# A change to a kernel

A Trainium2 kernel in raw Bass. Each change is traced through the code before it is run; then its result is given, and at the end why.

## The inputs

The reference program's inputs, by name, type and shape:

~~~text
x: float32 [32, 128, 256]
ctx_1024: float32 [32, 128, 256]
fside_BxSxS2_0: float32 [32, 128, 128]
mask_BxS2_ff1: float32 [32, 128]
L0_attn_Wq: float32 [256, 256]
L0_attn_Wk: float32 [256, 256]
L0_attn_Wv: float32 [256, 256]
L0_attn_Wo: float32 [256, 256]
L0_xattn_Wq: float32 [256, 256]
L0_xattn_bq: float32 [256]
L0_xattn_Wk: float32 [256, 256]
L0_xattn_bk: float32 [256]
L0_xattn_Wv: float32 [256, 256]
L0_xattn_bv: float32 [256]
L0_xattn_Wo: float32 [256, 256]
L0_xattn_bo: float32 [256]
L0_ffn_w_gate: float32 [1024, 256]
L0_ffn_w_up: float32 [1024, 256]
L0_ffn_w_down: float32 [256, 1024]
~~~

## The kernel

This version passes the check below. Parts that the changes do not touch are left out, as marked.

~~~python
from contextlib import ExitStack
import numpy as np
import concourse.bass as bass
from concourse import mybir
F32 = mybir.dt.float32
F32R = mybir.dt.float32r
F16 = mybir.dt.float16
BF16 = mybir.dt.bfloat16
ALU = mybir.AluOpType
ACT = mybir.ActivationFunctionType
AXX = mybir.AxisListType.X
P = 128
B, T, D = 32, 128, 256
H, DH = 16, 16
KT = D // P
INNER = 1024
IT = INNER // P
HG = 4
NG = H // HG
VW = DH + 1
SLOTS = 4
PART_OF_SLOT = {"q": (0, 0, 1, 1), "k": (0, 1, 0, 1)}
EPS = 1e-5
SCALE = DH ** -0.5
NEG = -1e30
MAGIC = 1.5 * 2.0 ** 23
QMAX = 127.0
GB = 4
NGRP = B // GB
LOOP_FIRST, LOOP_LAST = 1, B // 4 - 1
# ... lines 31 to 33 left out
    def n(self, k=0, times=1):
        return self.i * (4 * times) + (self.u + k) * times
    def half(self, k, times):
        return self.i * (2 * times) + (self.u + k) // 2 * times
    def par(self, k=0):
        return (self.u + k) % 2
    def pair_par(self, k=0):
        return (self.u + k) // 2 % 2
    def has(self, k):
        return not isinstance(self.i, int) or 0 <= 4 * self.i + self.u + k < B
def over_units(eng, unit, drain):
    for u in range(4 * LOOP_FIRST):
        unit(Unit(u // 4, u % 4))
    with eng.Fori(LOOP_FIRST, LOOP_LAST) as i:
        for u in range(4):
            unit(Unit(i, u))
    for n in range(4 * LOOP_LAST, B + drain):
        unit(Unit(n // 4, n % 4))
def wait(eng, sem, value):
    if not isinstance(value, int) or value > 0:
        eng.wait_ge(sem, value)
# ... lines 55 to 63 left out
def setup_block(nc, m, a):
    with ExitStack() as ctx:
        def sb(name, shape, dt):
            return ctx.enter_context(nc.sbuf_tensor(name, shape, dt))
        def sem(name):
            return ctx.enter_context(nc.semaphore(name))
# ... lines 70 to 76 left out
        ones_set, sizes_done, sums_done = sem("ones_set"), sem("sizes_done"), sem("sums_done")
        step, act_step = sem("setup_step"), sem("setup_act")
# ... lines 79 to 94 left out
        def _(sp):
            for n in ("gate", "up", "down"):
                sp.dma_start(raw[n][:, :].rearrange("p (k n) -> p k n", n=a[n].shape[1]),
                             a[n].rearrange("(k p) n -> p k n", p=P)).then_inc(ffn_loaded, 16)
        @block.scalar
        def _(act):
# ... lines 101 to 104 left out
            nc.scalar.copy(m.ident_bf[:, :], consts[:, 0:P]).then_inc(act_step, 1)
            nc.scalar.copy(m.causal[:, :, :], consts[:, P:3 * P].rearrange("p (s t) -> p s t", s=2)).then_inc(act_step, 1)
            nc.scalar.copy(m.head_rows[:, :, :], sel_raw[:, :].rearrange("p (h t) -> p h t", t=P)).then_inc(act_step, 1)
            act.wait_ge(act_step, 4)
        @block.gpsimd
        def _(pool):
            nc.gpsimd.memset(ones[:, :], 1.0).then_inc(ones_set, 1)
            nc.gpsimd.memset(m.minus_half[:, :], -0.5).then_inc(ones_set, 1)
            nc.gpsimd.memset(m.eps_col[:, :], EPS).then_inc(ones_set, 1)
            pool.wait_ge(ones_set, 3)
        @block.tensor
        def _(pe):
            pe.wait_ge(ones_set, 1)
            pe.wait_ge(sizes_done, 3)
            nc.tensor.matmul(m.bank[0][:, 0:3], ones[:, :], sizes[:, :], start=True, stop=True).then_inc(sums_done, 1)
# ... lines 120 to 150 left out
def projection_block(nc, m, a):
    with ExitStack() as ctx:
        def sb(name, shape, dt):
            return ctx.enter_context(nc.sbuf_tensor(name, shape, dt))
        def sem(name):
            return ctx.enter_context(nc.semaphore(name))
        TOK = GB * T
# ... lines 158 to 162 left out
        part = {n: [sb(f"{n}_parts{j}", [P, 2, KT, TOK], F16) for j in range(2)] for n in ("q1", "k1", "k2")}
# ... lines 164 to 171 left out
        t_ps, ht_ready = sem("t_ps"), sem("ht_ready")
# ... lines 173 to 178 left out
        STORES = 8 * 16
# ... lines 180 to 209 left out
            def unit(i, v, _):
                if not isinstance(i, int) or i < NGRP // 2 - 1:
                    sp.wait_ge(k2_ps, i * 4 + 2 * v + 2)
                    load(i + 1, v)
                store(i, v)
# ... lines 215 to 351 left out
            def rsqrt(i, v):
                j = i * 2 + v
                pool.wait_ge(ve_ready, j + 1)
                nc.gpsimd.tensor_tensor(rstd[:, :], ve[:, :], m.minus_half[:, :], ALU.pow).then_inc(rs_ready, 1)
# ... lines 356 to 370 left out
def attention_block(nc, m, a, cross):
    tag = "x" if cross else "s"
    qn, kn, vn, wo = ("q2", "k2", "v2", "wo2") if cross else ("q1", "k1", "v1", "wo1")
    DRAIN = 4 if cross else 2
    LN = 7 if cross else 2
    with ExitStack() as ctx:
        def sb(name, shape, dt):
            return ctx.enter_context(nc.sbuf_tensor(f"{tag}_{name}", shape, dt))
        def sem(name):
            return ctx.enter_context(nc.semaphore(f"{tag}_{name}"))
        s_bank, st_bank = m.bank[0:2], m.bank[2:4]
        y_bank, g_bank, u_bank, w_bank = m.bank[4:8]
        w_bf = w_bank[:, :].bitcast(BF16)
        mt_bf = (s_bank[0] if cross else u_bank)[:, :].bitcast(BF16)
        qs = [sb(f"q_stack{j}", [SLOTS * DH, H, 2 * T], F16) for j in range(2)]
        ks = [sb(f"k_stack{j}", [SLOTS * DH, H, 2 * T], F16) for j in range(2)]
        v = [sb(f"v{j}", [P, H, 2, VW], F16) for j in range(2)]
# ... lines 388 to 390 left out
        p_hi = sb("p_hi", [P, H, T], F16)
        p_lo = sb("p_lo", [P, H, T], F16)
        p_full = [sb(f"p_full{j}", [P, HG, T], F32) for j in range(2)]
        l_safe = sb("l_safe", [P, H], F32)
        l_inv = sb("l_inv", [P, H], F32)
        y = sb("y", [P, D], F32)
        y_t = sb("y_t", [P, KT, T], F32)
        stats = sb("stats", [P, 6], F32)
        mv = sb("mv", [P, 2], F32)
        ve = sb("ve", [P, 1], F32)
# ... lines 401 to 404 left out
        s_ready, max_done, nm_step, nm_ready = sem("s_ready"), sem("max_done"), sem("nm_step"), sem("nm_ready")
        mt_ps, mt_ready, st_ready, exp_done, pl_done = (
            sem("mt_ps"), sem("mt_ready"), sem("st_ready"), sem("exp_done"), sem("pl_done"))
        pv_done, y_step, y_ready, yt_ps, yt_ready, wo_done = (
            sem("pv_done"), sem("y_step"), sem("y_ready"), sem("yt_ps"), sem("yt_ready"), sem("wo_done"))
        pool_step = sem("pool_step")
        x_step, ve_ready, rs_ready, h_ready, ht_ps, ht_ready = (
            sem("x_step"), sem("ve_ready"), sem("rs_ready"), sem("h_ready"), sem("ht_ps"), sem("ht_ready"))
# ... lines 413 to 416 left out
            pos_full = sb("pos_full", [P, T], F32)
# ... lines 418 to 426 left out
            hq = sb("hq", [P, D], BF16)
# ... lines 428 to 431 left out
            cq = sb("cq", [P, INNER], BF16)
            cq_t = sb("cq_t", [P, IT, T], BF16)
# ... lines 434 to 440 left out
                sem("cr_ready"), sem("cq_ready"), sem("ct_ps"), sem("ct_ready"), sem("d_ps"), sem("out_ready"), sem("out_done"))
# ... lines 442 to 449 left out
        def _(sp):
# ... lines 451 to 461 left out
            def unit(t):
# ... lines 463 to 476 left out
                    for s in range(2):
                        sp.dma_start(m.scratch["q2"][s, :, bass.ts(t.half(-4, 1), 2 * T)].rearrange("(k p) t -> p k t", p=P),
                                     q_part[t.pair_par(-4)][:, s, :, :]).then_inc(q_stored[t.pair_par(-4)], 16)
                if cross and t.has(-4):
                    sp.wait_ge(out_ready, t.n(-3))
                    sp.dma_start(a["out"][t.n(-4)], m.x[:, t.n(-4), :]).then_inc(out_done, 16)
            if not cross:
                for j in range(2):
                    sp.sem_inc(q_stored[j], 32)
# ... lines 486 to 502 left out
        def _(pe):
# ... lines 504 to 552 left out
            def turn_max(t, k):
                pe.wait_ge(nm_ready, t.n(k + 1))
                nc.tensor.transpose(mt_bf[0:2 * H, 0:T], nm[:, :, :].rearrange("p s h -> p (s h)"),
                                    m.ident_bf[:, :]).then_inc(mt_ps, 1)
# ... lines 557 to 569 left out
                    last.then_inc(pv_done, 1)
            def turn_y(t):
                pe.wait_ge(y_ready, t.n(0))
                if t.has(-2):
                    pe.wait_ge(ht_ready, t.n(-1))
                for k in range(KT):
                    last = nc.tensor.transpose(w_bank[:, k * T:(k + 1) * T], y[:, k * P:(k + 1) * P], m.ident[:, :])
                last.then_inc(yt_ps, 1)
            def project(t):
                pe.wait_ge(yt_ready, t.n(0))
                for k in range(KT):
                    last = nc.tensor.matmul(w_bank[:, D:2 * D], y_t[:, k, :], m.wt[wo][:, k, :],
                                            start=(k == 0), stop=(k == KT - 1))
                last.then_inc(wo_done, 1)
            def turn_h(t):
                pe.wait_ge(h_ready, t.n(-1))
                if cross and t.has(-4):
                    pe.wait_ge(ct_ready, t.n(-3))
                for k in range(KT):
                    if cross:
                        last = nc.tensor.transpose(w_bf[:, k * T:(k + 1) * T], hq[:, k * P:(k + 1) * P], m.ident_bf[:, :])
                    else:
                        last = nc.tensor.transpose(w_bank[:, k * T:(k + 1) * T], h[:, k * P:(k + 1) * P], m.ident[:, :])
                last.then_inc(ht_ps, 1)
# ... lines 594 to 612 left out
            def turn_c(t):
                pe.wait_ge(cq_ready, t.n(-3))
                if t.has(-2):
                    pe.wait_ge(x_step, t.n(-2, LN) + 1)
                elif t.has(-3):
                    pe.wait_ge(ht_ready, t.n(-2))
                for j in range(IT):
                    last = nc.tensor.transpose(w_bf[:, j * T:(j + 1) * T], cq[:, j * P:(j + 1) * P], m.ident_bf[:, :])
                last.then_inc(ct_ps, 1)
            def down(t):
                pe.wait_ge(ct_ready, t.n(-3))
                if t.has(1):
                    pe.wait_ge(max_done, t.n(2, NG))
# ... lines 626 to 628 left out
                    last = nc.tensor.matmul(s_bank[1][:, 0:D], cq_t[:, j, :], m.ternary["down"][:, j, :],
                                            start=(j == 0), stop=(j == IT - 1))
                last.then_inc(d_ps, 1)
            def unit(t):
                nxt, cur, prev = t.has(1), t.has(0), t.has(-1)
                if nxt:
                    scores(t, 1, 0)
                if cur:
                    turned_scores(t, 0)
                if prev:
                    weighted_values(t, -1, 3)
                if cross and t.has(-3):
                    gate_up(t, 0)
                if nxt:
                    scores(t, 1, 1)
                if cur:
                    turned_scores(t, 1)
                if cross and t.has(-4):
                    turn_c(t)
                if nxt:
                    scores(t, 1, 2)
                if cross and t.has(-3):
                    gate_up(t, 1)
                if t.has(-2) and not cross:
                    turn_h(t)
                if nxt:
                    scores(t, 1, 3)
                if cur:
                    turned_scores(t, 2)
                    weighted_values(t, 0, 0)
                if t.has(-2) and cross:
                    turn_h(t)
                if prev and not cross:
                    turn_y(t)
                if cur:
                    turned_scores(t, 3)
                if nxt:
                    turn_max(t, 1)
                if cur:
                    weighted_values(t, 0, 1)
                if prev and cross:
                    turn_y(t)
                if cur:
                    weighted_values(t, 0, 2)
                if cross and t.has(-4):
                    down(t)
                if prev:
                    project(t)
                if not cross and t.u % 2 and t.has(-3):
                    cross_queries(t)
            if cross:
                pe.wait_ge(ident_ready, 1)
            first = Unit(0, -1)
            for g in range(NG):
                scores(first, 1, g)
            turn_max(first, 1)
            over_units(pe, unit, DRAIN)
        @block.scalar
        def _(act):
            def maxima(t, k):
                act.wait_ge(mt_ps, t.n(k + 1))
                nc.scalar.copy(nm_t[:, :], mt_bf[0:2 * H, 0:T]).then_inc(mt_ready, 1)
# ... lines 691 to 695 left out
                nc.scalar.activation(p_full[g % 2][:, :, :], bank, ACT.Exp).then_inc(exp_done, 1)
            def turned_rows(t):
                act.wait_ge(ht_ps, t.n(-1))
                rows = w_bf if cross else w_bank
                half = t.par(-2) * T
                dst = hq_t[:, :, :] if cross else h_t[t.pair_par(-2)][:, :, half:half + T]
                nc.scalar.copy(dst, rows[:, 0:D].rearrange("p (k t) -> p k t", t=T)).then_inc(ht_ready, 1)
            def turned_y(t):
                act.wait_ge(yt_ps, t.n(0))
                nc.scalar.copy(y_t[:, :, :], w_bank[:, 0:D].rearrange("p (k t) -> p k t", t=T)).then_inc(yt_ready, 1)
            def gate_tanh(t, j):
                if j == 0:
                    act.wait_ge(gs_ready, t.n(-2))
                act.wait_ge(gu_ps, t.n(-3, 2) + j + 1)
                nc.scalar.activation(tanh[:, :], g_bank[:, :], ACT.Tanh,
                                     scale=gate_scale[t.par(-3)][:, :]).then_inc(th_done, 1)
            def unit(t):
                nxt, cur, prev = t.has(1), t.has(0), t.has(-1)
                if cross and t.has(-4):
                    act.wait_ge(cr_ready, t.n(-3))
                    nc.scalar.activation(cq[:, :], c[:, :], ACT.Copy, bias=-MAGIC).then_inc(cq_ready, 1)
                if cur:
                    exps(t, 0)
                if cross and t.has(-3):
                    gate_tanh(t, 0)
                if cur:
                    exps(t, 1)
                if cross and t.has(-4):
                    act.wait_ge(ct_ps, t.n(-3))
                    nc.scalar.copy(cq_t[:, :, :], w_bf[:, :].rearrange("p (j t) -> p j t", t=T)).then_inc(ct_ready, 1)
                if cross and t.has(-3):
                    gate_tanh(t, 1)
                if t.has(-2) and not cross:
                    turned_rows(t)
                if cur:
                    exps(t, 2)
                if t.has(-2) and cross:
                    turned_rows(t)
                if prev and not cross:
                    turned_y(t)
                if nxt:
                    maxima(t, 1)
                if cur:
                    exps(t, 3)
                if prev and cross:
                    turned_y(t)
                if not cross and t.u % 2 and t.has(-3):
                    act.wait_ge(q_full_ready, t.half(-1, 1))
                    act.wait_ge(q_stored[t.pair_par(-3)], stored_count(t))
                    nc.scalar.copy(q_part[t.pair_par(-3)][:, 0, :, :], q_full[:, :, :]).then_inc(q_hi, 1)
            def stored_count(t):
                return t.i * 32 + (t.u - 3) // 4 * 32 + 32
            maxima(Unit(0, -1), 1)
            over_units(act, unit, DRAIN)
        @block.vector
        def _(dve):
            def row_max(t, k, g):
# ... lines 753 to 758 left out
            def split_max(t, k):
                dve.wait_ge(max_done, t.n(k + 1, NG))
                nc.vector.tensor_copy(nm[:, 0, :], neg_max[:, :]).then_inc(nm_step, 1)
            def split_rest(t, k):
                dve.wait_ge(nm_step, t.n(k + 1))
                nc.vector.tensor_tensor(nm[:, 1, :], neg_max[:, :], nm[:, 0, :], ALU.subtract).then_inc(nm_ready, 1)
# ... lines 765 to 771 left out
            def normalise(t):
                dve.wait_ge(y_step, t.n(-1, 2) + 2)
                nc.vector.tensor_tensor(heads(y[:, :]), yv[:, :, 0:DH],
                                        l_inv[:, :].unsqueeze(2).to_broadcast([P, H, DH]), ALU.mult).then_inc(y_ready, 1)
# ... lines 776 to 787 left out
            def row_moments():
                nc.vector.bn_aggr(mv[:, :], stats[:, :]).then_inc(ve_ready, 1)
            def next_rows(t):
                dve.wait_ge(rs_ready, t.n(-1))
                ins = nc.vector.tensor_scalar(h[:, :], m.x[:, t.n(-2), :], mv[:, 0:1], rstd[:, :], ALU.subtract, ALU.mult)
                ins.then_inc(x_step if cross else h_ready, 1)
            def row_sizes(t):
                dve.wait_ge(x_step, t.n(-2, LN) + 3)
                nc.vector.tensor_reduce(act_scale[:, :], h[:, :], AXX, ALU.max, apply_absolute_value=True).then_inc(x_step, 1)
            def row_ranges(t):
                dve.wait_ge(x_step, t.n(-2, LN) + 4)
                nc.vector.tensor_scalar(amax[:, :], act_scale[:, :], 1e-5, None, ALU.max).then_inc(x_step, 1)
# ... lines 800 to 805 left out
            def scaled_rows(t):
                dve.wait_ge(x_step, t.n(-2, LN) + 6)
                nc.vector.tensor_scalar(h_round[:, :], h[:, :], act_scale[:, :], QMAX, ALU.mult, ALU.mult).then_inc(x_step, 1)
            def rounded_rows(t):
                dve.wait_ge(x_step, t.n(-2, LN) + 7)
                nc.vector.tensor_scalar(hq[:, :], h_round[:, :], MAGIC, MAGIC, ALU.add, ALU.subtract).then_inc(h_ready, 1)
# ... lines 812 to 818 left out
            def product_size(t):
                dve.wait_ge(c_done, t.n(-2, 2))
                nc.vector.tensor_reduce(cmax[:, 0:1], c[:, :], AXX, ALU.max,
                                        apply_absolute_value=True).then_inc(q_step, 1)
            def product_range(t):
                dve.wait_ge(q_step, t.n(-3, 5) + 1)
                nc.vector.tensor_scalar(cmax[:, 1:2], cmax[:, 0:1], prod_scale[t.par(-3)][:, :], 1e-5, ALU.mult,
                                        ALU.max).then_inc(q_step, 1)
            def product_inverse(t):
                dve.wait_ge(q_step, t.n(-3, 5) + 2)
                nc.vector.reciprocal(cmax[:, 2:3], cmax[:, 1:2]).then_inc(q_step, 1)
# ... lines 830 to 835 left out
            def round_product(t):
                dve.wait_ge(q_step, t.n(-3, 5) + 5)
                cc = c[:, :]
                nc.vector.tensor_scalar(cc, cc, cmax[:, 3:4], MAGIC, ALU.mult, ALU.add).then_inc(cr_ready, 1)
            def output(t):
                x = m.x[:, t.n(-4), :]
                dve.wait_ge(d_ps, t.n(-3))
                nc.vector.scalar_tensor_tensor(out=x, in0=s_bank[1][:, 0:D], scalar=down_scale[t.par(-4)][:, :], in1=x,
                                               op0=ALU.mult, op1=ALU.add).then_inc(out_ready, 1)
            def side_turned(t, k):
                par = t.par(k)
                dve.wait_ge(rawt_in[par], t.half(k, 16) + 16)
                wait(dve, post_ready, t.n(k))
                link(dve, nc.vector.tensor_scalar(pos_full[:, :], raw_t[par][:, :], m.key_col[:, bass.ds(t.n(k), 1)], None,
                                                  ALU.add), post_step, t.n(k + 1))
                wait(dve, st_ready, t.n(k - 1, NG))
                nc.vector.tensor_copy(pos_hi[par][:, :], pos_full[:, :]).then_inc(post_mid, 1)
            def unit(t):
                nxt, prev, post = t.has(1), t.has(-1), t.has(-2)
                ffn, quant = cross and t.has(-3), cross and post
                if post:
                    dve.wait_ge(x_step, t.n(-2, LN) + 1)
                if nxt:
# ... lines 859 to 868 left out
                    row_moments()
                if prev:
                    normalise(t)
                if ffn:
                    gated_product(t, 0)
                if nxt:
                    row_max(t, 1, 1)
                if post:
                    next_rows(t)
                if nxt:
                    row_max(t, 1, 2)
                if quant:
                    row_sizes(t)
                if ffn:
                    gated_product(t, 1)
                if quant:
                    row_ranges(t)
                if nxt:
                    row_max(t, 1, 3)
                if quant:
                    row_scales(t)
                if nxt:
                    split_max(t, 1)
                if quant:
                    scaled_rows(t)
                if nxt:
                    split_rest(t, 1)
                if quant:
                    rounded_rows(t)
                if ffn:
                    product_size(t)
                if cross and nxt:
                    side_turned(t, 1)
                if ffn:
                    product_range(t)
                    product_inverse(t)
                if cross and t.has(-4):
                    output(t)
                if ffn:
                    product_factors(t)
                if prev:
                    residual(t)
                if ffn:
                    round_product(t)
                if not cross and t.u % 2 and t.has(-3):
                    dve.wait_ge(q_ps, t.half(-1, 1))
                    wait(dve, q_lo, t.half(-3, 1))
                    for mt in range(KT):
                        ins = nc.vector.tensor_scalar(q_full[:, mt, :], g_bank[:, mt * 2 * T:(mt + 1) * 2 * T],
                                                      m.bias_q[:, mt:mt + 1], SCALE, ALU.add, ALU.mult)
                    ins.then_inc(q_full_ready, 1)
            first = Unit(0, -1)
            if cross:
                nc.vector.tensor_copy(ident_r[:, :], m.ident[:, :]).then_inc(ident_ready, 1)
                side_turned(first, 1)
            for g in range(NG):
                row_max(first, 1, g)
            split_max(first, 1)
            split_rest(first, 1)
            over_units(dve, unit, DRAIN)
        @block.gpsimd
        def _(pool):
            def side_rows(t, k):
                par = t.par(k)
                pool.wait_ge(rawn_in[par], t.half(k, 16) + 16)
                wait(pool, s_ready, t.n(k - 1, NG))
                nc.gpsimd.tensor_tensor(pos_n[par][:, :], raw_n[par][:, :], m.key_neg[:, bass.ts(t.n(k), T)],
                                        ALU.add).then_inc(posn_ready, 1)
            def side_rest(t, k):
                pool.wait_ge(post_mid, t.n(k + 1))
                nc.gpsimd.tensor_tensor(pos_lo[t.par(k)][:, :], pos_full[:, :], pos_hi[t.par(k)][:, :].bitcast(F32),
                                        ALU.subtract).then_inc(post_ready, 1)
            def add_bias(b):
                nc.gpsimd.tensor_tensor(m.x[:, b, :], m.x[:, b, :], m.bias_o[:, :], ALU.add).then_inc(bo_ready, 1)
            def rsqrt(t):
                pool.wait_ge(ve_ready, t.n(-1))
                nc.gpsimd.tensor_tensor(ve[:, :], mv[:, 1:2], m.eps_col[:, :], ALU.add).then_inc(pool_step, 1)
                pool.wait_ge(pool_step, t.n(-1))
                nc.gpsimd.tensor_tensor(rstd[:, :], ve[:, :], m.minus_half[:, 0:1], ALU.pow).then_inc(rs_ready, 1)
            def unit(t):
                if cross and t.has(0):
                    add_bias(t.n(0))
                if t.has(-2):
                    rsqrt(t)
                for g in range(NG):
                    if t.has(0):
                        pool.wait_ge(exp_done, t.n(0, NG) + g + 1)
                        nc.gpsimd.tensor_tensor(p_lo[:, g * HG:(g + 1) * HG, :], p_full[g % 2][:, :, :],
                                                p_hi[:, g * HG:(g + 1) * HG, :], ALU.subtract).then_inc(pl_done, 1)
                    if g == 1 and cross and t.has(2):
                        side_rows(t, 2)
                if cross and t.has(1):
                    side_rest(t, 1)
                if not cross and t.u % 2 and t.has(-3):
# ... lines 963 to 965 left out
            if cross:
                first = Unit(0, -1)
                side_rows(first, 1)
                side_rows(first, 2)
                side_rest(first, 1)
            over_units(pool, unit, DRAIN)
def build(nc, a):
    m = Memory()
    with ExitStack() as ctx:
        def sb(name, shape, dt):
            return ctx.enter_context(nc.sbuf_tensor(name, shape, dt))
        m.bank = [ctx.enter_context(nc.psum_tensor(f"bank{j}", [P, 512], F32)) for j in range(8)]
        m.x = sb("x", [P, B, D], F32)
        m.wt = {n: sb(n, [P, KT, D], F32) for n in ("wq1", "wk1", "wv1", "wo1", "wq2", "wk2", "wv2", "wo2")}
        m.ternary = {n: sb("t_" + n, [P, a[n].shape[0] // P, a[n].shape[1]], BF16) for n in ("gate", "up", "down")}
        m.bias_q, m.bias_k = sb("bias_q", [P, KT], F32), sb("bias_k", [P, KT], F32)
        m.bias_v, m.bias_o = sb("bias_v", [P, D], F32), sb("bias_o", [P, D], F32)
        m.key_neg, m.key_col, m.nan_col = sb("key_neg", [P, B * T], F32), sb("key_col", [P, B], F32), sb("nan_col", [P, B], F32)
        m.ident, m.ident_bf = sb("ident", [P, P], F32), sb("ident_bf", [P, P], BF16)
# ... lines 985 to 991 left out
        m.scratch = {n: nc.dram_tensor("parts_" + n, (2, D, B * T), F16).ap() for n in ("q1", "k1", "q2", "k2")}
        m.scratch |= {n: nc.dram_tensor("parts_" + n, (B, T, H * 2 * VW), F16).ap() for n in ("v1", "v2")}
        setup_block(nc, m, a)
        projection_block(nc, m, a)
        attention_block(nc, m, a, cross=False)
        attention_block(nc, m, a, cross=True)
# ... lines 998 to 1001 left out
    return consts, np.repeat(head_rows, P, axis=1)
def kernel(x, ctx_1024, fside_BxSxS2_0, mask_BxS2_ff1, L0_attn_Wq, L0_attn_Wk, L0_attn_Wv, L0_attn_Wo,
# ... lines 1004 to 1023 left out
    a = {n[3:]: nc.dram_tensor(n, v.shape, mybir.dt.from_np(v.dtype), kind="ExternalInput").ap() for n, v in arrays.items()}
    a["out"] = nc.dram_tensor("out_x", (B, T, D), F32, kind="ExternalOutput").ap()
# ... lines 1026 to 1029 left out
~~~

## The check

Each version is built for the chip and then run in the instruction-level simulator with its race detector on. The run must end, and the outputs must be finite and agree with the reference within bounds. A version can fail by a data race, a semaphore race, a deadlock, NaN or inf, wrong values, a read of memory that it has not written, or a refusal by the build. The simulator fills memory that was never written with NaN and refuses most reads of bytes that still belong to an earlier tile.

## Change 1, to the kernel above

~~~diff
--- before.py
+++ after.py
@@ -42,12 +42,12 @@
     def has(self, k):
         return not isinstance(self.i, int) or 0 <= 4 * self.i + self.u + k < B
 def over_units(eng, unit, drain):
-    for u in range(4 * LOOP_FIRST):
-        unit(Unit(u // 4, u % 4))
+    for n in range(4 * LOOP_FIRST + 1):
+        unit(Unit(n // 4, n % 4))
     with eng.Fori(LOOP_FIRST, LOOP_LAST) as i:
-        for u in range(4):
+        for u in range(1, 5):
             unit(Unit(i, u))
-    for n in range(4 * LOOP_LAST, B + drain):
+    for n in range(4 * LOOP_LAST + 1, B + drain):
         unit(Unit(n // 4, n % 4))
 def wait(eng, sem, value):
     if not isinstance(value, int) or value > 0:
@@ -105,13 +105,20 @@
             nc.scalar.copy(m.ident_bf[:, :], consts[:, 0:P]).then_inc(act_step, 1)
             nc.scalar.copy(m.causal[:, :, :], consts[:, P:3 * P].rearrange("p (s t) -> p s t", s=2)).then_inc(act_step, 1)
             nc.scalar.copy(m.head_rows[:, :, :], sel_raw[:, :].rearrange("p (h t) -> p h t", t=P)).then_inc(act_step, 1)
-            act.wait_ge(act_step, 4)
+            for n in ("wo1", "wo2"):
+                nc.scalar.copy(m.split[n][0][:, :, :], m.wt[n][:, :, :]).then_inc(act_step, 1)
+            act.wait_ge(act_step, 6)
         @block.gpsimd
         def _(pool):
             nc.gpsimd.memset(ones[:, :], 1.0).then_inc(ones_set, 1)
             nc.gpsimd.memset(m.minus_half[:, :], -0.5).then_inc(ones_set, 1)
             nc.gpsimd.memset(m.eps_col[:, :], EPS).then_inc(ones_set, 1)
             pool.wait_ge(ones_set, 3)
+            for j, n in enumerate(("wo1", "wo2")):
+                pool.wait_ge(act_step, 5 + j)
+                nc.gpsimd.tensor_tensor(m.split[n][1][:, :, :], m.wt[n][:, :, :], m.split[n][0][:, :, :].bitcast(F32),
+                                        ALU.subtract).then_inc(ones_set, 1)
+            pool.wait_ge(ones_set, 5)
         @block.tensor
         def _(pe):
             pe.wait_ge(ones_set, 1)
@@ -371,7 +378,7 @@
 def attention_block(nc, m, a, cross):
     tag = "x" if cross else "s"
     qn, kn, vn, wo = ("q2", "k2", "v2", "wo2") if cross else ("q1", "k1", "v1", "wo1")
-    DRAIN = 4 if cross else 2
+    DRAIN = 5 if cross else 2
     LN = 7 if cross else 2
     with ExitStack() as ctx:
         def sb(name, shape, dt):
@@ -381,6 +388,7 @@
         s_bank, st_bank = m.bank[0:2], m.bank[2:4]
         y_bank, g_bank, u_bank, w_bank = m.bank[4:8]
         w_bf = w_bank[:, :].bitcast(BF16)
+        ht_bf = u_bank[:, :].bitcast(BF16)
         mt_bf = (s_bank[0] if cross else u_bank)[:, :].bitcast(BF16)
         qs = [sb(f"q_stack{j}", [SLOTS * DH, H, 2 * T], F16) for j in range(2)]
         ks = [sb(f"k_stack{j}", [SLOTS * DH, H, 2 * T], F16) for j in range(2)]
@@ -394,7 +402,9 @@
         l_safe = sb("l_safe", [P, H], F32)
         l_inv = sb("l_inv", [P, H], F32)
         y = sb("y", [P, D], F32)
-        y_t = sb("y_t", [P, KT, T], F32)
+        yt_full = sb("yt_full", [P, KT, T], F32)
+        yt_hi = sb("yt_hi", [P, KT, T], F32R)
+        yt_lo = sb("yt_lo", [P, KT, T], F32R)
         stats = sb("stats", [P, 6], F32)
         mv = sb("mv", [P, 2], F32)
         ve = sb("ve", [P, 1], F32)
@@ -405,8 +415,8 @@
         s_ready, max_done, nm_step, nm_ready = sem("s_ready"), sem("max_done"), sem("nm_step"), sem("nm_ready")
         mt_ps, mt_ready, st_ready, exp_done, pl_done = (
             sem("mt_ps"), sem("mt_ready"), sem("st_ready"), sem("exp_done"), sem("pl_done"))
-        pv_done, y_step, y_ready, yt_ps, yt_ready, wo_done = (
-            sem("pv_done"), sem("y_step"), sem("y_ready"), sem("yt_ps"), sem("yt_ready"), sem("wo_done"))
+        pv_done, y_step, y_ready, yt_ps, yt_mid, yt_ready, wo_done = (
+            sem("pv_done"), sem("y_step"), sem("y_ready"), sem("yt_ps"), sem("yt_mid"), sem("yt_ready"), sem("wo_done"))
         pool_step = sem("pool_step")
         x_step, ve_ready, rs_ready, h_ready, ht_ps, ht_ready = (
             sem("x_step"), sem("ve_ready"), sem("rs_ready"), sem("h_ready"), sem("ht_ps"), sem("ht_ready"))
@@ -477,9 +487,9 @@
                     for s in range(2):
                         sp.dma_start(m.scratch["q2"][s, :, bass.ts(t.half(-4, 1), 2 * T)].rearrange("(k p) t -> p k t", p=P),
                                      q_part[t.pair_par(-4)][:, s, :, :]).then_inc(q_stored[t.pair_par(-4)], 16)
-                if cross and t.has(-4):
-                    sp.wait_ge(out_ready, t.n(-3))
-                    sp.dma_start(a["out"][t.n(-4)], m.x[:, t.n(-4), :]).then_inc(out_done, 16)
+                if cross and t.has(-5):
+                    sp.wait_ge(out_ready, t.n(-4))
+                    sp.dma_start(a["out"][t.n(-5)], m.x[:, t.n(-5), :]).then_inc(out_done, 16)
             if not cross:
                 for j in range(2):
                     sp.sem_inc(q_stored[j], 32)
@@ -570,24 +580,28 @@
                     last.then_inc(pv_done, 1)
             def turn_y(t):
                 pe.wait_ge(y_ready, t.n(0))
-                if t.has(-2):
+                if cross and t.has(-4):
+                    pe.wait_ge(ct_ready, t.n(-3))
+                elif not cross and t.has(-2):
                     pe.wait_ge(ht_ready, t.n(-1))
                 for k in range(KT):
                     last = nc.tensor.transpose(w_bank[:, k * T:(k + 1) * T], y[:, k * P:(k + 1) * P], m.ident[:, :])
                 last.then_inc(yt_ps, 1)
             def project(t):
                 pe.wait_ge(yt_ready, t.n(0))
-                for k in range(KT):
-                    last = nc.tensor.matmul(w_bank[:, D:2 * D], y_t[:, k, :], m.wt[wo][:, k, :],
-                                            start=(k == 0), stop=(k == KT - 1))
+                products = [(y_part, w_part, k) for k in range(KT)
+                            for y_part, w_part in ((yt_hi, 0), (yt_hi, 1), (yt_lo, 0))]
+                for j, (y_part, w_part, k) in enumerate(products):
+                    last = nc.tensor.matmul(w_bank[:, D:2 * D], y_part[:, k, :], m.split[wo][w_part][:, k, :],
+                                            start=(j == 0), stop=(j == len(products) - 1))
                 last.then_inc(wo_done, 1)
             def turn_h(t):
                 pe.wait_ge(h_ready, t.n(-1))
-                if cross and t.has(-4):
-                    pe.wait_ge(ct_ready, t.n(-3))
+                if cross and t.has(-3):
+                    pe.wait_ge(c_done, t.n(-2, 2))
                 for k in range(KT):
                     if cross:
-                        last = nc.tensor.transpose(w_bf[:, k * T:(k + 1) * T], hq[:, k * P:(k + 1) * P], m.ident_bf[:, :])
+                        last = nc.tensor.transpose(ht_bf[:, k * T:(k + 1) * T], hq[:, k * P:(k + 1) * P], m.ident_bf[:, :])
                     else:
                         last = nc.tensor.transpose(w_bank[:, k * T:(k + 1) * T], h[:, k * P:(k + 1) * P], m.ident[:, :])
                 last.then_inc(ht_ps, 1)
@@ -614,11 +628,12 @@
                 pe.wait_ge(cq_ready, t.n(-3))
                 if t.has(-2):
                     pe.wait_ge(x_step, t.n(-2, LN) + 1)
-                elif t.has(-3):
-                    pe.wait_ge(ht_ready, t.n(-2))
                 for j in range(IT):
                     last = nc.tensor.transpose(w_bf[:, j * T:(j + 1) * T], cq[:, j * P:(j + 1) * P], m.ident_bf[:, :])
                 last.then_inc(ct_ps, 1)
+            def output_read(t):
+                if cross and t.has(-5):
+                    pe.wait_ge(out_ready, t.n(-4))
             def down(t):
                 pe.wait_ge(ct_ready, t.n(-3))
                 if t.has(1):
@@ -629,7 +644,7 @@
                     last = nc.tensor.matmul(s_bank[1][:, 0:D], cq_t[:, j, :], m.ternary["down"][:, j, :],
                                             start=(j == 0), stop=(j == IT - 1))
                 last.then_inc(d_ps, 1)
-            def unit(t):
+            def self_unit(t):
                 nxt, cur, prev = t.has(1), t.has(0), t.has(-1)
                 if nxt:
                     scores(t, 1, 0)
@@ -637,52 +652,81 @@
                     turned_scores(t, 0)
                 if prev:
                     weighted_values(t, -1, 3)
-                if cross and t.has(-3):
-                    gate_up(t, 0)
                 if nxt:
                     scores(t, 1, 1)
                 if cur:
                     turned_scores(t, 1)
-                if cross and t.has(-4):
-                    turn_c(t)
                 if nxt:
                     scores(t, 1, 2)
-                if cross and t.has(-3):
-                    gate_up(t, 1)
-                if t.has(-2) and not cross:
+                if t.has(-2):
                     turn_h(t)
                 if nxt:
                     scores(t, 1, 3)
                 if cur:
                     turned_scores(t, 2)
                     weighted_values(t, 0, 0)
-                if t.has(-2) and cross:
+                if prev:
+                    turn_y(t)
+                if cur:
+                    turned_scores(t, 3)
+                if nxt:
+                    turn_max(t, 1)
+                if cur:
+                    weighted_values(t, 0, 1)
+                    weighted_values(t, 0, 2)
+                if prev:
+                    project(t)
+                if t.u % 2 and t.has(-3):
+                    cross_queries(t)
+            def cross_unit(t):
+                nxt, cur, prev = t.has(1), t.has(0), t.has(-1)
+                if nxt:
+                    scores(t, 1, 0)
+                if cur:
+                    turned_scores(t, 0)
+                if prev:
+                    weighted_values(t, -1, 3)
+                if t.has(-3):
+                    gate_up(t, 0)
+                output_read(t)
+                if nxt:
+                    scores(t, 1, 1)
+                if cur:
+                    turned_scores(t, 1)
+                if t.has(-4):
+                    turn_c(t)
+                if nxt:
+                    scores(t, 1, 2)
+                if cur:
+                    weighted_values(t, 0, 0)
+                if prev:
+                    turn_y(t)
+                if t.has(-3):
+                    gate_up(t, 1)
+                if cur:
+                    turned_scores(t, 2)
+                    weighted_values(t, 0, 1)
+                if nxt:
+                    scores(t, 1, 3)
+                if cur:
+                    turned_scores(t, 3)
+                if prev:
+                    project(t)
+                if nxt:
+                    turn_max(t, 1)
+                if t.has(-2):
                     turn_h(t)
-                if prev and not cross:
-                    turn_y(t)
-                if cur:
-                    turned_scores(t, 3)
-                if nxt:
-                    turn_max(t, 1)
-                if cur:
-                    weighted_values(t, 0, 1)
-                if prev and cross:
-                    turn_y(t)
                 if cur:
                     weighted_values(t, 0, 2)
-                if cross and t.has(-4):
+                if t.has(-4):
                     down(t)
-                if prev:
-                    project(t)
-                if not cross and t.u % 2 and t.has(-3):
-                    cross_queries(t)
             if cross:
                 pe.wait_ge(ident_ready, 1)
             first = Unit(0, -1)
             for g in range(NG):
                 scores(first, 1, g)
             turn_max(first, 1)
-            over_units(pe, unit, DRAIN)
+            over_units(pe, cross_unit if cross else self_unit, DRAIN)
         @block.scalar
         def _(act):
             def maxima(t, k):
@@ -696,57 +740,75 @@
                 nc.scalar.activation(p_full[g % 2][:, :, :], bank, ACT.Exp).then_inc(exp_done, 1)
             def turned_rows(t):
                 act.wait_ge(ht_ps, t.n(-1))
-                rows = w_bf if cross else w_bank
+                rows = ht_bf if cross else w_bank
                 half = t.par(-2) * T
                 dst = hq_t[:, :, :] if cross else h_t[t.pair_par(-2)][:, :, half:half + T]
                 nc.scalar.copy(dst, rows[:, 0:D].rearrange("p (k t) -> p k t", t=T)).then_inc(ht_ready, 1)
             def turned_y(t):
                 act.wait_ge(yt_ps, t.n(0))
-                nc.scalar.copy(y_t[:, :, :], w_bank[:, 0:D].rearrange("p (k t) -> p k t", t=T)).then_inc(yt_ready, 1)
+                nc.scalar.copy(yt_full[:, :, :], w_bank[:, 0:D].rearrange("p (k t) -> p k t", t=T))
+                nc.scalar.copy(yt_hi[:, :, :], w_bank[:, 0:D].rearrange("p (k t) -> p k t", t=T)).then_inc(yt_mid, 1)
             def gate_tanh(t, j):
                 if j == 0:
                     act.wait_ge(gs_ready, t.n(-2))
                 act.wait_ge(gu_ps, t.n(-3, 2) + j + 1)
                 nc.scalar.activation(tanh[:, :], g_bank[:, :], ACT.Tanh,
                                      scale=gate_scale[t.par(-3)][:, :]).then_inc(th_done, 1)
-            def unit(t):
+            def self_unit(t):
                 nxt, cur, prev = t.has(1), t.has(0), t.has(-1)
-                if cross and t.has(-4):
-                    act.wait_ge(cr_ready, t.n(-3))
-                    nc.scalar.activation(cq[:, :], c[:, :], ACT.Copy, bias=-MAGIC).then_inc(cq_ready, 1)
                 if cur:
                     exps(t, 0)
-                if cross and t.has(-3):
-                    gate_tanh(t, 0)
-                if cur:
                     exps(t, 1)
-                if cross and t.has(-4):
-                    act.wait_ge(ct_ps, t.n(-3))
-                    nc.scalar.copy(cq_t[:, :, :], w_bf[:, :].rearrange("p (j t) -> p j t", t=T)).then_inc(ct_ready, 1)
-                if cross and t.has(-3):
-                    gate_tanh(t, 1)
-                if t.has(-2) and not cross:
+                if t.has(-2):
                     turned_rows(t)
                 if cur:
                     exps(t, 2)
-                if t.has(-2) and cross:
-                    turned_rows(t)
-                if prev and not cross:
+                if prev:
                     turned_y(t)
                 if nxt:
                     maxima(t, 1)
                 if cur:
                     exps(t, 3)
-                if prev and cross:
-                    turned_y(t)
-                if not cross and t.u % 2 and t.has(-3):
+                if t.u % 2 and t.has(-3):
                     act.wait_ge(q_full_ready, t.half(-1, 1))
                     act.wait_ge(q_stored[t.pair_par(-3)], stored_count(t))
                     nc.scalar.copy(q_part[t.pair_par(-3)][:, 0, :, :], q_full[:, :, :]).then_inc(q_hi, 1)
+            def cross_unit(t):
+                nxt, cur, prev = t.has(1), t.has(0), t.has(-1)
+                if t.has(-4):
+                    act.wait_ge(cr_ready, t.n(-3))
+                    nc.scalar.activation(cq[:, :], c[:, :], ACT.Copy, bias=-MAGIC).then_inc(cq_ready, 1)
+                if cur:
+                    exps(t, 0)
+                if t.has(-3):
+                    gate_tanh(t, 0)
+                if cur:
+                    exps(t, 1)
+                if t.has(-4):
+                    act.wait_ge(ct_ps, t.n(-3))
+                    nc.scalar.copy(cq_t[:, :, :], w_bf[:, :].rearrange("p (j t) -> p j t", t=T)).then_inc(ct_ready, 1)
+                if prev:
+                    turned_y(t)
+                if t.has(-3):
+                    gate_tanh(t, 1)
+                if cur:
+                    exps(t, 2)
+                    exps(t, 3)
+                if nxt:
+                    maxima(t, 1)
+                    side_lead(t, 1)
+                if t.has(-2):
+                    turned_rows(t)
+            def side_lead(t, k):
+                act.wait_ge(post_step, t.n(k + 1))
+                wait(act, st_ready, t.n(k - 1, NG))
+                nc.scalar.copy(pos_hi[t.par(k)][:, :], pos_full[:, :]).then_inc(post_mid, 1)
             def stored_count(t):
                 return t.i * 32 + (t.u - 3) // 4 * 32 + 32
+            if cross:
+                side_lead(Unit(0, -1), 1)
             maxima(Unit(0, -1), 1)
-            over_units(act, unit, DRAIN)
+            over_units(act, cross_unit if cross else self_unit, DRAIN)
         @block.vector
         def _(dve):
             def row_max(t, k, g):
@@ -838,21 +900,12 @@
                 cc = c[:, :]
                 nc.vector.tensor_scalar(cc, cc, cmax[:, 3:4], MAGIC, ALU.mult, ALU.add).then_inc(cr_ready, 1)
             def output(t):
-                x = m.x[:, t.n(-4), :]
-                dve.wait_ge(d_ps, t.n(-3))
-                nc.vector.scalar_tensor_tensor(out=x, in0=s_bank[1][:, 0:D], scalar=down_scale[t.par(-4)][:, :], in1=x,
+                x = m.x[:, t.n(-5), :]
+                dve.wait_ge(d_ps, t.n(-4))
+                nc.vector.scalar_tensor_tensor(out=x, in0=s_bank[1][:, 0:D], scalar=down_scale[t.par(-5)][:, :], in1=x,
                                                op0=ALU.mult, op1=ALU.add).then_inc(out_ready, 1)
-            def side_turned(t, k):
-                par = t.par(k)
-                dve.wait_ge(rawt_in[par], t.half(k, 16) + 16)
-                wait(dve, post_ready, t.n(k))
-                link(dve, nc.vector.tensor_scalar(pos_full[:, :], raw_t[par][:, :], m.key_col[:, bass.ds(t.n(k), 1)], None,
-                                                  ALU.add), post_step, t.n(k + 1))
-                wait(dve, st_ready, t.n(k - 1, NG))
-                nc.vector.tensor_copy(pos_hi[par][:, :], pos_full[:, :]).then_inc(post_mid, 1)
-            def unit(t):
+            def self_unit(t):
                 nxt, prev, post = t.has(1), t.has(-1), t.has(-2)
-                ffn, quant = cross and t.has(-3), cross and post
                 if post:
                     dve.wait_ge(x_step, t.n(-2, LN) + 1)
                 if nxt:
@@ -869,63 +922,86 @@
                     row_moments()
                 if prev:
                     normalise(t)
-                if ffn:
-                    gated_product(t, 0)
                 if nxt:
                     row_max(t, 1, 1)
                 if post:
                     next_rows(t)
                 if nxt:
                     row_max(t, 1, 2)
-                if quant:
-                    row_sizes(t)
-                if ffn:
-                    gated_product(t, 1)
-                if quant:
-                    row_ranges(t)
-                if nxt:
                     row_max(t, 1, 3)
-                if quant:
-                    row_scales(t)
-                if nxt:
                     split_max(t, 1)
-                if quant:
-                    scaled_rows(t)
-                if nxt:
                     split_rest(t, 1)
-                if quant:
-                    rounded_rows(t)
-                if ffn:
-                    product_size(t)
-                if cross and nxt:
-                    side_turned(t, 1)
-                if ffn:
-                    product_range(t)
-                    product_inverse(t)
-                if cross and t.has(-4):
-                    output(t)
-                if ffn:
-                    product_factors(t)
                 if prev:
                     residual(t)
-                if ffn:
-                    round_product(t)
-                if not cross and t.u % 2 and t.has(-3):
+                if t.u % 2 and t.has(-3):
                     dve.wait_ge(q_ps, t.half(-1, 1))
                     wait(dve, q_lo, t.half(-3, 1))
                     for mt in range(KT):
                         ins = nc.vector.tensor_scalar(q_full[:, mt, :], g_bank[:, mt * 2 * T:(mt + 1) * 2 * T],
                                                       m.bias_q[:, mt:mt + 1], SCALE, ALU.add, ALU.mult)
                     ins.then_inc(q_full_ready, 1)
+            def cross_unit(t):
+                nxt, prev, post, ffn = t.has(1), t.has(-1), t.has(-2), t.has(-3)
+                if post:
+                    dve.wait_ge(x_step, t.n(-2, LN) + 1)
+                if nxt:
+                    row_max(t, 1, 0)
+                if post:
+                    row_stats(t)
+                if t.has(-5):
+                    output(t)
+                if post:
+                    dve.wait_ge(x_step, t.n(-2, LN) + 2)
+                if prev:
+                    row_sums(t)
+                if post:
+                    row_moments()
+                if prev:
+                    inverse_sums(t)
+                if nxt:
+                    row_max(t, 1, 1)
+                if prev:
+                    normalise(t)
+                if ffn:
+                    gated_product(t, 0)
+                if post:
+                    next_rows(t)
+                if nxt:
+                    row_max(t, 1, 2)
+                if post:
+                    row_sizes(t)
+                if ffn:
+                    gated_product(t, 1)
+                if post:
+                    row_ranges(t)
+                if nxt:
+                    row_max(t, 1, 3)
+                if post:
+                    row_scales(t)
+                if nxt:
+                    split_max(t, 1)
+                if post:
+                    scaled_rows(t)
+                if nxt:
+                    split_rest(t, 1)
+                if post:
+                    rounded_rows(t)
+                if ffn:
+                    product_size(t)
+                    product_range(t)
+                    product_inverse(t)
+                    product_factors(t)
+                    round_product(t)
+                if prev:
+                    residual(t)
             first = Unit(0, -1)
             if cross:
                 nc.vector.tensor_copy(ident_r[:, :], m.ident[:, :]).then_inc(ident_ready, 1)
-                side_turned(first, 1)
             for g in range(NG):
                 row_max(first, 1, g)
             split_max(first, 1)
             split_rest(first, 1)
-            over_units(dve, unit, DRAIN)
+            over_units(dve, cross_unit if cross else self_unit, DRAIN)
         @block.gpsimd
         def _(pool):
             def side_rows(t, k):
@@ -934,10 +1010,19 @@
                 wait(pool, s_ready, t.n(k - 1, NG))
                 nc.gpsimd.tensor_tensor(pos_n[par][:, :], raw_n[par][:, :], m.key_neg[:, bass.ts(t.n(k), T)],
                                         ALU.add).then_inc(posn_ready, 1)
+            def side_turned(t, k):
+                pool.wait_ge(rawt_in[t.par(k)], t.half(k, 16) + 16)
+                nc.gpsimd.tensor_tensor(pos_full[:, :], raw_t[t.par(k)][:, :],
+                                        m.key_col[:, bass.ds(t.n(k), 1)].to_broadcast([P, T]),
+                                        ALU.add).then_inc(post_step, 1)
             def side_rest(t, k):
                 pool.wait_ge(post_mid, t.n(k + 1))
                 nc.gpsimd.tensor_tensor(pos_lo[t.par(k)][:, :], pos_full[:, :], pos_hi[t.par(k)][:, :].bitcast(F32),
                                         ALU.subtract).then_inc(post_ready, 1)
+            def turned_y_rest(t):
+                pool.wait_ge(yt_mid, t.n(0))
+                nc.gpsimd.tensor_tensor(yt_lo[:, :, :], yt_full[:, :, :], yt_hi[:, :, :].bitcast(F32),
+                                        ALU.subtract).then_inc(yt_ready, 1)
             def add_bias(b):
                 nc.gpsimd.tensor_tensor(m.x[:, b, :], m.x[:, b, :], m.bias_o[:, :], ALU.add).then_inc(bo_ready, 1)
             def rsqrt(t):
@@ -945,18 +1030,29 @@
                 nc.gpsimd.tensor_tensor(ve[:, :], mv[:, 1:2], m.eps_col[:, :], ALU.add).then_inc(pool_step, 1)
                 pool.wait_ge(pool_step, t.n(-1))
                 nc.gpsimd.tensor_tensor(rstd[:, :], ve[:, :], m.minus_half[:, 0:1], ALU.pow).then_inc(rs_ready, 1)
+            def rests(t, g):
+                pool.wait_ge(exp_done, t.n(0, NG) + g + 1)
+                nc.gpsimd.tensor_tensor(p_lo[:, g * HG:(g + 1) * HG, :], p_full[g % 2][:, :, :],
+                                        p_hi[:, g * HG:(g + 1) * HG, :], ALU.subtract).then_inc(pl_done, 1)
             def unit(t):
-                if cross and t.has(0):
-                    add_bias(t.n(0))
+                cur = t.has(0)
                 if t.has(-2):
                     rsqrt(t)
-                for g in range(NG):
-                    if t.has(0):
-                        pool.wait_ge(exp_done, t.n(0, NG) + g + 1)
-                        nc.gpsimd.tensor_tensor(p_lo[:, g * HG:(g + 1) * HG, :], p_full[g % 2][:, :, :],
-                                                p_hi[:, g * HG:(g + 1) * HG, :], ALU.subtract).then_inc(pl_done, 1)
-                    if g == 1 and cross and t.has(2):
-                        side_rows(t, 2)
+                if cur:
+                    rests(t, 0)
+                if cross and t.has(2):
+                    side_rows(t, 2)
+                if cur:
+                    rests(t, 1)
+                if t.has(-1):
+                    turned_y_rest(t)
+                if cross and t.has(1):
+                    side_turned(t, 1)
+                if cur:
+                    if cross:
+                        add_bias(t.n(0))
+                    rests(t, 2)
+                    rests(t, 3)
                 if cross and t.has(1):
                     side_rest(t, 1)
                 if not cross and t.u % 2 and t.has(-3):
@@ -967,6 +1063,7 @@
                 first = Unit(0, -1)
                 side_rows(first, 1)
                 side_rows(first, 2)
+                side_turned(first, 1)
                 side_rest(first, 1)
             over_units(pool, unit, DRAIN)
 def build(nc, a):
@@ -977,6 +1074,7 @@
         m.bank = [ctx.enter_context(nc.psum_tensor(f"bank{j}", [P, 512], F32)) for j in range(8)]
         m.x = sb("x", [P, B, D], F32)
         m.wt = {n: sb(n, [P, KT, D], F32) for n in ("wq1", "wk1", "wv1", "wo1", "wq2", "wk2", "wv2", "wo2")}
+        m.split = {n: [sb(f"{n}_{part}", [P, KT, D], F32R) for part in ("hi", "lo")] for n in ("wo1", "wo2")}
         m.ternary = {n: sb("t_" + n, [P, a[n].shape[0] // P, a[n].shape[1]], BF16) for n in ("gate", "up", "down")}
         m.bias_q, m.bias_k = sb("bias_q", [P, KT], F32), sb("bias_k", [P, KT], F32)
         m.bias_v, m.bias_o = sb("bias_v", [P, D], F32), sb("bias_o", [P, D], F32)
~~~

### Trace

1. The diff, in order.
 - `over_units`: prologue n=0..4, loop u=1..4, epilogue from 29.
 - Setup: ACT and Pool fill `m.split`; `act_step` reaches 6 and `ones_set` reaches 5.
 - Cross `DRAIN` becomes 5. `ht_bf` is a view of `u_bank`.
 - `y_t` becomes `yt_full`, `yt_hi`, `yt_lo`; `yt_mid` is new.
 - SP output lags 5 units.
 - PE: `turn_y`, `project`, `turn_h` and `turn_c` change waits or operands; `output_read` is new; cross order is rewritten.
 - ACT: two copies in `turned_y`; `side_lead` is new.
 - DVE: `output` lags 5; `side_turned` leaves; `residual` comes last.
 - Pool: `side_turned`, `turned_y_rest`, and `add_bias` moved.
 - Build: `m.split`, four F32R tensors.

2. Loop numbers. `Fori(1, 7)` gives i=1..6. With u=1..4, n runs 5..8 on the first trip and 25..28 on the last. The prologue ends at 4 and the epilogue covers 29..36 in cross. Each n occurs once. For dynamic i, `has` is always true: n=5 gives row 0 for k=-5, and n=28 gives row 30 for k=2. Both are in range. For u=4, `par` and `pair_par` equal their values at u=0, and `half` gives 2i+2. `stored_count` is used only for odd u. SP's prefetch lines are left out; a prefetch of k=4 would name row 32 at n=28, but no printed line shows one.

3. Setup. ACT copies `wo1` and `wo2` to the hi parts, with `act_step` 5 and 6. Pool waits 5 and 6, subtracts, and waits `ones_set` 5. PE's `ones_set` >= 1 is still met by the first memset. Is `m.wt` loaded before ACT reads it? The weight loads and ACT's first lines are left out, so this stays open. All SBUF operands are legal on Pool. Growth is 8 KiB for the split weights and 2 KiB for y; the total cannot be formed.

4. y parts. `turned_y` writes `yt_full` with no increment, then `yt_hi` with `yt_mid`. Does the second increment cover the first copy? The Trainium skill's page "PSUM — Partial Sum Buffer" calls ScalarE's queue strict FIFO. The second copy's completion stands for both on that footing, as does the existing pair of `q_full` writes on the Vector queue with one increment. Pool waits `yt_mid` n, writes `yt_lo`, and increments `yt_ready`. PE's `project` waits `yt_ready` n. Reuse: ACT's next write waits for `yt_ps` n+1, whose transposes follow `project(t)` on PE, and matmuls complete in order. That covers hi and lo; `yt_full` is covered since `project` waited for Pool's subtraction. The six F32R products fill 256 columns with start only on j=0.

5. `w_bank` in cross. Writers are `turn_c`, `turn_y` and `project`. Before `turn_c(t)`: ACT's y copies ended before `project(t-1)`, and DVE's `residual(t-1)` is covered by `x_step` 7(n-2)+1. From n=34 the last residual (unit 32) was already waited for at 33. Before `turn_y(t)`: `ct_ready` n-3 closes ACT's read of `w_bf` for n>=4. For n=1..3, `y_ready` n comes from `normalise(t)`, behind `residual(t-1)` on the Vector queue. `project` waits past both ACT reads, so its write to the bank's other half meets no reader. In self, `turn_y` keeps `ht_ready`, and `turn_h(t+1)` follows `project(t)` plus the h chain. No bank overlap appears.

6. `u_bank` in cross. `turn_h` at n=3 waits `c_done` >= 2; at n=20, >= 36; at n=33, >= 62. That is both halves of rows up to n-3, so DVE has finished reading. Next, `gate_up(t+1,0)` overwrites the bank after ACT's `turned_rows(t)`. Is that ordered, now that `turn_y` has lost its `ht_ready` wait? The body is left out. In the passing order, though, unit 34 ran `gate_up(34,0)` on row 31 with no `turn_y(33)` before it, and `turn_c`'s removed wait came after. So the read of `hq_t` there needed a wait inside `gate_up` that covers the ACT copy; the same wait protects `u_bank`.

7. `hq`. `turn_h(t-1)` now follows `project(t-1)`, so the `x_step` wait no longer proves it read `hq`. Can `rounded_rows(t)` overwrite it? DVE passes `gated_product(t,0)` first, which consumes PE's `gate_up(t,0)`, behind `turn_h(t-1)` on PE. This holds at n=3 and n=33; at n=2 no earlier `turn_h` exists. Closed.

8. `s_bank[1]`. `down(t)` waits `max_done` 4(n+2) while scores exist. `output(t+1)` waits `d_ps` n-3. PE's `output_read(t+1)` waits `out_ready` n-3 before `scores(t+1,1,1)` and before the next `down`. Unit 5 uses value 1; unit 36 uses 32. The intervening `scores(...,0)` body is left out, but the `mt_bf` use of bank 0 matches group 0 there. `down_scale[par(-5)]` equals `par(-3)`: `output(t)` reads it, and `product_factors(t)` is issued later on DVE behind the `q_step` waits, so row n-5 is read before row n-3 replaces it.

9. Side positions. Prologue: Pool `post_step` 1, ACT `side_lead` waits n(2)=1 and gives `post_mid` 1, Pool `side_rest` waits 1. At n=5 the values are 7, 7, 7. `pos_full` is rewritten only after Pool's own `side_rest`, which waited for ACT. `pos_hi` reuse is closed by `st_ready` 4n. Pool reads `pos_full` in the same partitions, after the chained waits. The broadcast `key_col` operand is in SBUF. SP's reuse of `raw_t` is in lines left out; `post_step` keeps its totals.

10. Does cross lock up? PE in unit t reaches `weighted_values(t,0,0)`. This needs Pool `rests(0)` and, by its overwrite of `y_bank`, `normalise(t)`. DVE needs `row_max(t,1,1)` for that; PE issued those scores earlier. Pool's `rsqrt` needs `row_moments`, behind `row_sums`, fed by PE's early group 3 product. `turn_y` feeds ACT; Pool's `turned_y_rest` follows `rests(1)`, with `exps(t,1)` earlier on ACT. `gate_up(t,1)` feeds DVE before `split_rest`; `project` needs Pool only up to `turned_y_rest`. Then come `turn_max`, `maxima`, `side_lead`, `side_rest`, and the next `turned_scores`. No edge points back.

11. Self lock-up? Pool waits `yt_mid` before `rests(2)`. ACT reaches `turned_y` after `exps(2)`, which needs buffer 0 freed by `rests(0)`. `exps(3)` needs `rests(1)`, already ahead of the wait. PE's group 2 product and `project` both follow. The order is feasible.

12. Counts in DVE cross. `x_step` per row is residual 1, stats 2, rows 3, sizes 4, ranges 5, scales 6, scaled 7. `residual(t)` at the end adds 7(n-1)+1 after scaled's 7(n-1). `add_bias(n)` still precedes `residual` of row n by a unit. SP waits `out_ready` n-4 for row n-5; unit 36 stores row 31.

13. Weighing. No printed line gives a fault. Open points are the left-out weight-load wait, SP's prefetch depth at n=28, and ACT's rounding into F32R, on which the Trainium skill does not say. The riskiest new access is `turn_h` into `u_bank`, closed by `pe.wait_ge(c_done, t.n(-2, 2))` and the wait that `gate_up` must contain. The forecast is a pass; a data race on an unseen load would be the next most likely result.

Verdict before the run: it passes the check (chance of passing: 75 in 100).

### Result

The version passed the check.

## Why change 1 passed

A near version failed with a data race:

~~~text
PsumBankConflict: PSUM bank conflict (core 0): DVE READ(bank7) and the earlier PE WRITE(bank7) both use PSUM bank 7, partitions 0-31, and nothing orders them: the earlier instruction is PE instruction #4375 and engine DVE is only synchronized with PE instructions through #4372.
Prior Instruction I-5003 :  PE Matmult out=[dt.bfloat16@bank7_set+128:[[1024, 128], [1, 128]]] in=[dt.bfloat16@ident_bf_set:[[128, 128], [1, 128]], dt.bfloat16@x_hq_set+128:[[256, 128], [1, 128]]] start_tensor_calc=True stop_tensor_calc=True is_transpose=True tile_size=(128, 128) tile_position=(0, 0)  update:S[x_ht_ps]++1
[cut]
~~~

From that version to this one:

~~~diff
--- before.py
+++ after.py
@@ -389,4 +389,5 @@
         y_bank, g_bank, u_bank, w_bank = m.bank[4:8]
         w_bf = w_bank[:, :].bitcast(BF16)
+        ht_bf = u_bank[:, :].bitcast(BF16)
         mt_bf = (s_bank[0] if cross else u_bank)[:, :].bitcast(BF16)
         qs = [sb(f"q_stack{j}", [SLOTS * DH, H, 2 * T], F16) for j in range(2)]
@@ -582,6 +583,4 @@
                 if cross and t.has(-4):
                     pe.wait_ge(ct_ready, t.n(-3))
-                elif cross and t.has(-3):
-                    pe.wait_ge(ht_ready, t.n(-2))
                 elif not cross and t.has(-2):
                     pe.wait_ge(ht_ready, t.n(-1))
@@ -599,9 +598,9 @@
             def turn_h(t):
                 pe.wait_ge(h_ready, t.n(-1))
-                if cross and not t.has(-1) and t.has(-4):
-                    pe.wait_ge(ct_ready, t.n(-3))
+                if cross and t.has(-3):
+                    pe.wait_ge(c_done, t.n(-2, 2))
                 for k in range(KT):
                     if cross:
-                        last = nc.tensor.transpose(w_bf[:, k * T:(k + 1) * T], hq[:, k * P:(k + 1) * P], m.ident_bf[:, :])
+                        last = nc.tensor.transpose(ht_bf[:, k * T:(k + 1) * T], hq[:, k * P:(k + 1) * P], m.ident_bf[:, :])
                     else:
                         last = nc.tensor.transpose(w_bank[:, k * T:(k + 1) * T], h[:, k * P:(k + 1) * P], m.ident[:, :])
@@ -630,6 +629,4 @@
                 if t.has(-2):
                     pe.wait_ge(x_step, t.n(-2, LN) + 1)
-                if t.has(-3):
-                    pe.wait_ge(ht_ready, t.n(-2))
                 for j in range(IT):
                     last = nc.tensor.transpose(w_bf[:, j * T:(j + 1) * T], cq[:, j * P:(j + 1) * P], m.ident_bf[:, :])
@@ -744,5 +741,5 @@
             def turned_rows(t):
                 act.wait_ge(ht_ps, t.n(-1))
-                rows = w_bf if cross else w_bank
+                rows = ht_bf if cross else w_bank
                 half = t.par(-2) * T
                 dst = hq_t[:, :, :] if cross else h_t[t.pair_par(-2)][:, :, half:half + T]
~~~

The easiest place to break was the late cross-block `turn_h`. `cross_unit` issues `project(t)`, then `turn_max`, then `turn_h`, while DVE runs `residual(t)` last.

In the near version `turn_h` wrote `w_bf`, bank 7. The message names its second transpose (`x_hq_set+128`, updating `x_ht_ps`) as PE #4375, with DVE synchronized only through #4372. That gap fits `project`'s last matmul followed by one `turn_max` and two `turn_h` transposes. The DVE read is likely `residual` of `w_bank[:, D:2 * D]`; its body is left out and the message does not name it. Those bytes would be disjoint from the transpose's, but the PSUM page's rule and the message both go by bank and 32-partition quadrant.

In the kernel before the change, `turn_h` preceded `project(t)`, and its `h_ready` wait followed `residual(t-1)` on DVE.

Here `ht_bf = u_bank[:, :].bitcast(BF16)` takes the write out of bank 7. `pe.wait_ge(c_done, t.n(-2, 2))` requires both products of every row through n-3: 2 at n=3, 62 at n=33. ACT's read must be ordered before the next `gate_up`, whose body is left out. Its need for `hq_t` makes a covering wait likely.

The trace in hindsight. The forecast was right. Step 6 decided it, with the bank 7 accounting in step 5. The trace did not spell out the collision avoided, `turn_h(t)` against `residual(t)` after `project(t)`; it only listed bank 7's writers without `turn_h`. Step 6's ACT ordering and step 7's `hq` reuse rested on inferred waits in `gate_up` and `gated_product`, and steps 8, 10 and 11 partly on unseen bodies. In the simulator the pass settles the open doubts on weight loads, SP prefetch, space and F32R agreement within the check's bounds. It settles nothing about the chip.

To carry over. When a PSUM write moves past another engine's handoff on the same bank, check every reader still pending at the new position by bank and quadrant, even for disjoint columns. If the write gets another bank instead, check the waits for that bank's old readers and its next writer.
